# A change to a kernel

A Trainium2 kernel in raw Bass. Each change is traced through the code before it is run; then its result is given, and at the end why.

## The inputs

From the reference program:

~~~python
kernel_name = 'mk_seq_postln_d2_jaxref_r8_ea76f7'
~~~

The reference program's inputs, by name, type and shape:

~~~text
L0_attn_inputs: float32 [4, 512, 128]
L0_attn_ln_gamma: float32 [128]
L0_attn_ln_beta: float32 [128]
L0_attn_Wq: float32 [16, 16]
L0_attn_bq: float32 [16]
L0_attn_Wk: float32 [16, 16]
L0_attn_bk: float32 [16]
L0_attn_Wv: float32 [16, 16]
L0_attn_bv: float32 [16]
L0_attn_Wp: float32 [16, 16]
L0_attn_u_bias: float32 [8, 16]
L0_attn_v_bias: float32 [8, 16]
L0_attn_Wo: float32 [128, 128]
L0_attn_bo: float32 [128]
L0_ffn_rms_w: float32 [128]
L0_ffn_gate_w: float32 [8, 128]
L0_ffn_W1: float32 [8, 128, 512]
L0_ffn_b1: float32 [8, 512]
L0_ffn_W2: float32 [8, 512, 128]
L0_ffn_b2: float32 [8, 128]
L1_attn_W_in: float32 [128, 512]
L1_attn_b_in: float32 [512]
L1_attn_conv_w: float32 [256, 1, 3]
L1_attn_conv_b: float32 [256]
L1_attn_Wa: float32 [256, 256]
L1_attn_ba: float32 [256]
L1_attn_Wb: float32 [256, 256]
L1_attn_bb: float32 [256]
L1_attn_Wc: float32 [256, 256]
L1_attn_bc: float32 [256]
L1_attn_Wo: float32 [256, 128]
L1_attn_bo: float32 [128]
L1_attn_gamma: float32 [128]
L1_attn_beta: float32 [128]
L1_ffn_router_w: float32 [128, 14]
L1_ffn_w1: float32 [14, 128, 256]
L1_ffn_b1: float32 [14, 256]
L1_ffn_w2: float32 [14, 256, 128]
L1_ffn_b2: float32 [14, 128]
~~~

## The kernel

This version passes the check below. Parts that the changes do not touch are left out, as marked.

~~~python
from contextlib import ExitStack
import numpy as np
import concourse.bass as bass
from concourse import mybir
from concourse.alu_op_type import AluOpType as ALU
F32 = mybir.dt.float32
I32 = mybir.dt.int32
U32 = mybir.dt.uint32
ACT = mybir.ActivationFunctionType
AX = mybir.AxisListType
P = 128
B, S, D = 4, 512, 128
TB = S // P
NTOK = B * TB
H, DH = 8, 16
HG = 4
NG = H // HG
SCALE = float(D) ** -0.5
E0, F0 = 8, 512
E1, F1 = 14, 256
INNER = 256
NC = INNER // P
RING = 3
HP = 32
STEPS = B * NG * 2 * TB
DW = D + 1
REGION = B * S
def slot_tiles(experts):
    most = (B * S + experts * (P - 1)) // P
    return -(-most // RING) * RING
NT0, NT1 = slot_tiles(E0), slot_tiles(E1)
WW0 = F0 + F0 + F0 // P + D
WW1 = F1 + F1 + F1 // P + D
def columns(fields):
    at, out = 0, {}
    for name, width in fields:
        out[name] = (at, width)
        at += width
    return out, at
FIELDS_A = [("ident", P), ("tri", P), ("wq", P), ("wk0", P), ("wk1", P), ("wv", 2 * D), ("m1_0", P), ("m2_0", P),
# ... lines 41 to 43 left out
FIELDS_T = [("cos0", S), ("cos1", S), ("sin0", S), ("sin1", S), ("ka0", S), ("ka1", S), ("kb0", S), ("kb1", S)]
FIELDS_E = [("upper", P), ("ones", P), ("rms", D), ("gate", E0),
            ("rev0", NTOK * E0), ("thr0", NTOK * E0), ("slot0", NT0 * E0)]
FIELDS_R = [("bo1", D), ("gamma1", 1), ("beta1", 1), ("win", 2 * INNER), ("bin", 2 * NC), ("cw", NC * 3), ("cb", NC),
# ... lines 48 to 50 left out
FIELDS_B = FIELDS_E + FIELDS_R
COL_A, WIDE_A = columns(FIELDS_A)
COL_T, WIDE_T = columns(FIELDS_T)
COL_B, WIDE_B = columns(FIELDS_E)
COL_R, WIDE_R = columns(FIELDS_R)
def plan_attention():
    jobs, plan = [], []
    def put(event):
        if event[0] == "job":
            jobs.append(event[1:])
            plan.append(("job", len(jobs) - 1))
        else:
            plan.append(event)
    per = NG * 2 * TB
    later = {}
    def at(step, *events):
        later.setdefault(step, []).extend(events)
# ... lines 68 to 80 left out
        first = 3 if b == 1 else 0
# ... lines 82 to 126 left out
def plan_after_experts(l, steps_of=lambda b: [("normed", b)]):
    plan = [("sum", 0)]
    for b in range(1, B + 1):
        if b < B:
            plan.append(("sum", b))
        plan += steps_of(b - 1)
    return plan
def plan_recurrence():
    return [
        ("sum", 0), ("sum", 1), ("z", 0), ("turn", 0), ("in", 0), ("normed", 0), ("z", 1), ("turn", 1), ("sum", 2),
        ("conv", 0), ("sc", 0), ("sg", 0), ("in", 1), ("u", 0), ("z", 2), ("turn", 2), ("conv", 1), ("sc", 1), ("sg", 1),
        ("gate", 0, 0), ("normed", 1), ("u", 1), ("sum", 3), ("gate", 0, 1), ("scan", 0, 0), ("normed", 2), ("z", 3),
        ("in", 2), ("sg", 2), ("scan", 0, 1), ("turn", 3), ("conv", 2), ("gate", 1, 0), ("sc", 2), ("u", 2), ("out", 0),
        ("gate", 1, 1), ("scan", 1, 0), ("x3", 0), ("router", 0), ("normed", 3), ("in", 3), ("sg", 3), ("conv", 3),
        ("scan", 1, 1), ("logits", 0), ("gate", 2, 0), ("sc", 3), ("u", 3), ("rank", 0), ("scatter", 0), ("out", 1),
        ("gate", 2, 1), ("scan", 2, 0), ("x3", 1), ("router", 1), ("scan", 2, 1), ("logits", 1), ("gate", 3, 0),
        ("rank", 1), ("scatter", 1), ("out", 2), ("gate", 3, 1), ("scan", 3, 0), ("x3", 2), ("router", 2),
        ("scan", 3, 1), ("logits", 2), ("rank", 2), ("out", 3), ("scatter", 2), ("x3", 3), ("router", 3), ("logits", 3),
        ("rank", 3), ("scatter", 3)]
def build(nc, x_in, ca_in, ct_in, cb_in, wp0_in, wp1_in, out):
# ... lines 147 to 159 left out
    xs = [nc.dram_tensor(f"regions_{l}", ((E + 1) * REGION, DW), F32, kind="Internal").ap() for l, E in ((0, E0), (1, E1))]
    ys = [nc.dram_tensor(f"returned_{l}", (B * S, D), F32, kind="Internal").ap() for l in range(2)]
    x_view = x_in.rearrange("b (t p) d -> p (b t) d", p=P)
    out_view = out.rearrange("b (t p) d -> p (b t) d", p=P)
    with ExitStack() as ctx:
        def sb(name, shape, dt=F32):
            return ctx.enter_context(nc.sbuf_tensor(name, shape, dt))
        def sem(name):
            return ctx.enter_context(nc.semaphore(name))
        banks = ctx.enter_context(nc.psum_tensor("banks", [P, 8, 512], F32))
        bank = [banks[:, i, :] for i in range(8)]
        ca = sb("ca", [P, WIDE_A])
        cb = sb("cb", [P, WIDE_B])
        def A(name, rows=slice(None)):
            at, w = COL_A[name]
            return ca[rows, at:at + w]
        def C(name, a=0, n=None, rows=slice(None)):
            at, w = COL_B[name]
            return cb[rows, at + a:at + a + (w - a if n is None else n)]
        QW = S + 1
        WW = max(WW0, WW1)
        ATT1 = WIDE_T + 6 * NG * S + 2 * NG * QW
        arena1 = sb("arena1", [P, max(ATT1, E1 * WW1 + RING * WW)])
        ct = arena1[:, 0:WIDE_T]
        at = WIDE_T
        def by_batch(width):
            nonlocal at
            v = arena1[:, at:at + 2 * NG * width].rearrange("p (r g q) -> p r g q", r=2, g=NG)
            at += 2 * NG * width
            return v
        ka, kb, qb, qa = by_batch(S), by_batch(S), by_batch(S), by_batch(QW)
        wp1 = arena1[:, 0:E1 * WW1]
        wbuf = arena1[:, E1 * WW1:E1 * WW1 + RING * WW].rearrange("p (r w) -> p r w", r=RING)
        def T(name):
            at, w = COL_T[name]
            return ct[:, at:at + w]
        REC = NC * 2 * 7 * S
        ATT2 = 2 * TB * H * HP + TB * HG * P + 3 * S
        arena2 = sb("arena2", [P, max(E0 * WW0 + ATT2, REC)])
        wp0 = arena2[:, 0:E0 * WW0]
        att = arena2[:, E0 * WW0:E0 * WW0 + ATT2]
        arena3 = sb("arena3", [P, 2 * 2 * TB * S])
        probT = arena3[:, :].rearrange("p (r j t q) -> p r j t q", r=2, j=HG, t=TB)
        cr2 = arena3[:, 0:WIDE_R]
        def R(name, a=0, n=None, rows=slice(None)):
            at, w = COL_R[name]
            return cr2[rows, at + a:at + a + (w - a if n is None else n)]
# ... lines 207 to 226 left out
        yb = work[:, RING * F0:RING * (F0 + D)].rearrange("p (r d) -> p r d", r=RING)
# ... lines 228 to 243 left out
        mva = sb("mva", [P, 2, NTOK, 2])
        rstda = sb("rstda", [P, 2, NTOK])
        half = sb("half", [P, NTOK])
        xnT2 = sb("xnT2", [P, S])
        zeros = sb("zeros", [P, DW])
        lg = sb("lg", [P, NTOK * E1])
        assert WIDE_R + RING * DW <= 4 * TB * S
        pick = sb("pick", [P, TB * E1])
        each = TB + 1
        own_flat, upto_flat, run = (sb(n, [P, E1 * each]) for n in ("own", "upto_tile", "run"))
        own_, upto_tile = (v[:, :].rearrange("p (e i) -> p e i", i=each) for v in (own_flat, upto_flat))
        sm = sb("sm", [P, 6, NTOK])
        pos = sb("pos", [P, NTOK], I32)
        rowsum = sb("rowsum", [P, 1])
        tab = sb("tab", [1, 4, NT1])
        offs = sb("offs", [1, NT1], I32)
        rows_at = sb("rows_at", [1, NT1], I32)
        back = sb("back", [P, NT1], I32)
        xt = arena3[:, 4 * TB * S - RING * DW:4 * TB * S].rearrange("p (r d) -> p r d", r=RING)
        xTs = t2[:, 0:RING * P].rearrange("p (r q) -> p r q", r=RING)
        rec_at = [0]
        def rec(*dims):
            n = int(np.prod(dims))
            v = arena2[:, rec_at[0]:rec_at[0] + n]
            rec_at[0] += n
            names = "abc"[:len(dims)]
            return v.rearrange(f"p ({' '.join(names)}) -> p {' '.join(names)}", **{k: d for k, d in zip(names, dims)})
        pj, cv, sg, uu, ga, gb, gc = (rec(2, NC, S) for _ in range(7))
        xns = (xnT[:, 0:S], t2[:, :])
        assert rec_at[0] <= REC
        s_x = [sem(f"s_xin{k}") for k in range(2)]
        s_ca = sem("s_ca")
        s_ct = sem("s_ct")
        s_cb = sem("s_cb")
        s_w0 = sem("s_w0")
        s_w1 = sem("s_w1")
        s_zs = [sem(f"s_zs{l}") for l in range(2)]
        s_ids = sem("s_ids")
        s_pick = [sem(f"s_pick{l}") for l in range(2)]
        s_pos = [sem(f"s_pos{l}") for l in range(2)]
        s_tab = [sem(f"s_tab{l}") for l in range(2)]
        s_back = [sem(f"s_back{l}") for l in range(2)]
# ... lines 286 to 312 left out
        s_cr = sem("s_cr")
        s_wo = sem("s_wo")
        s_var = sem("s_var")
        s_rte = sem("s_rte")
        s_disp = [sem(f"s_disp{l}") for l in range(2)]
        s_gath = [[sem(f"s_gath{l}_{b}") for b in range(B)] for l in range(2)]
        s_xload = [[sem(f"s_xload{l}_{r}") for r in range(RING)] for l in range(2)]
        s_ystore = [[sem(f"s_ystore{l}_{r}") for r in range(RING)] for l in range(2)]
        s_xT = [sem(f"s_xT{l}") for l in range(2)]
        s_xTs = [sem(f"s_xTs{l}") for l in range(2)]
        s_wb = [sem(f"s_wb{l}") for l in range(2)]
        s_h = [sem(f"s_h{l}") for l in range(2)]
        s_act = [sem(f"s_act{l}") for l in range(2)]
        s_y = [sem(f"s_y{l}") for l in range(2)]
        s_yb = [sem(f"s_yb{l}") for l in range(2)]
# ... lines 328 to 332 left out
        def free6(e):
            held = event6[turn[e] - 2]
            return (s_copied, copied[held]) if held in copied else (s_took, took[held])
# ... lines 336 to 352 left out
        DA, PT, CTX, JOB = bank[4], bank[5], bank[6], bank[7]
        NHALF = STEPS // TB
        def place_of_step(s):
            m, u = divmod(s, 2 * TB)
            return m // NG, m % NG, s // TB, u // 2, 2 * (u % 2)
# ... lines 358 to 362 left out
        for j in jobs:
            e = "a" if j[0] in by_act else "d"
            n_of[e] += 1
            done.append((s_outa if e == "a" else s_outd, n_of[e]))
        def after(name, *where):
            return done[number[(name, *where)]]
        block = ctx.enter_context(nc.Block())
        @block.sync
        def _(eng):
# ... lines 372 to 377 left out
            for l, E in ((0, E0), (1, E1)):
                for k in range(E + 1):
                    eng.dma_start(xs[l][k * REGION:(k + 1) * REGION, :].rearrange("(t p) d -> p t d", p=P),
                                  zeros[:, :].unsqueeze(1).broadcast_to([P, NTOK, DW])).then_inc(s_zs[l], 16)
                if l == 0:
                    eng.dma_start(wp0, wp0_in[:, :]).then_inc(s_w0, 16)
            def expert_rows(l, E, nt):
                def load(m, r):
                    at_row = eng.value_load(rows_at[0:1, bass.ds(m, 1)], min_val=0, max_val=(E + 1) * REGION - P)
                    eng.dma_start(xt[:, r, :], xs[l][bass.ds(at_row, P), :]).then_inc(s_xload[l][r], 16)
                def again(m, r):
                    eng.wait_ge(s_xT[l], m - RING + 1)
                    eng.wait_ge(s_back[l], m - RING + 1)
                    load(m, r)
                eng.wait_ge(s_disp[l], 16 * NTOK)
                eng.wait_ge(s_tab[l], 2)
                for m in range(2 * RING):
                    (again if m >= RING else load)(m, m % RING)
                with eng.Fori(2, nt // RING) as it:
                    for r in range(RING):
                        again(it * RING + r, r)
                for r in range(RING):
                    eng.wait_ge(s_ystore[l][r], 16 * (nt // RING))
                for b in range(B):
                    eng.dma_start(xa[:, b * TB:(b + 1) * TB, :],
                                  ys[l][b * S:(b + 1) * S, :].rearrange("(t p) d -> p t d", p=P)).then_inc(s_gath[l][b], 16)
            eng.wait_ge(s_pv, NHALF * TB)
            eng.dma_start(cr2, cb_in[:, WIDE_B:WIDE_B + WIDE_R]).then_inc(s_cr, 16)
            eng.wait_ge(s_xbo, B)
            expert_rows(0, E0, NT0)
            eng.wait_ge(*after("rank", B - 1))
            eng.dma_start(wp1, wp1_in[:, :]).then_inc(s_w1, 16)
            expert_rows(1, E1, NT1)
            for b in range(B):
                eng.wait_ge(s_fin, TB * (b + 1))
                eng.dma_start(out_view[:, b * TB:(b + 1) * TB, :], xc[:, b * TB:(b + 1) * TB, :]).then_inc(s_store, 16)
            eng.wait_ge(s_store, 16 * B)
        @block.gpsimd
        def _(eng):
# ... lines 417 to 424 left out
            steps = [0]
            def rsqrt(var, dst, width, scale, eps, need):
                eng.wait_ge(*need)
                if steps[0]:
                    eng.wait_ge(s_gstep, steps[0])
                eng.tensor_scalar(dst, var, scale, eps, ALU.mult, ALU.add).then_inc(s_gstep, 1)
                steps[0] += 1
                eng.wait_ge(s_gstep, steps[0])
                eng.tensor_tensor(dst, dst, half[:, 0:width], ALU.pow).then_inc(s_pow, 1)
            def scatter(l, b, rows_from):
                eng.wait_ge(s_zs[l], 16 * ((E0, E1)[l] + 1))
                eng.wait_ge(s_pos[l], b + 1)
                for t in range(b * TB, (b + 1) * TB):
                    eng.indirect_dma_start(xs[l][:, :], bass.IndirectOffsetOnAxis(ap=pos[:, t:t + 1], axis=0),
                                           rows_from[:, t, :], None).then_inc(s_disp[l], 16)
            for e in plan:
                kind, b = e[0], e[1]
# ... lines 442 to 470 left out
                elif kind == "q" and b:
# ... lines 472 to 477 left out
                    eng.wait_ge(s_qs, 3 * n + 1)
                    eng.tensor_scalar(t3[:, :], qa[:, r, g, 1:QW], A("pmask")[:, 0:1], None, ALU.mult).then_inc(s_qs, 1)
                    eng.tensor_scalar(qb[:, r, g, :], qa[:, r, g, 0:S], A("pmask")[:, 1:2], None, ALU.mult)\
                       .then_inc(s_qs, 1)
                    eng.wait_ge(s_qs, 3 * n + 3)
                    eng.tensor_tensor(qb[:, r, g, :], qb[:, r, g, :], t3[:, :], ALU.add).then_inc(s_q, 1)
                elif kind == "delta":
                    m, i = e[1], e[2]
                    b, g = divmod(m, NG)
                    eng.wait_ge(*after("corr", b))
                    if m:
                        eng.wait_ge(s_fixed, 8 * (m - 1) + 2 * i + 2)
# ... lines 490 to 515 left out
            def results(l, nt):
                def tokens(m, r, turn):
                    eng.wait_ge(s_xload[l][r], 16 * (turn + 1))
                    eng.tensor_copy(back[:, m:m + 1], xt[:, r, D:DW].bitcast(I32)).then_inc(s_back[l], 1)
                def store(m, r):
                    eng.wait_ge(s_yb[l], m + 1)
                    eng.wait_ge(s_back[l], m + 1)
                    eng.indirect_dma_start(ys[l][:, :], bass.IndirectOffsetOnAxis(ap=back[:, m:m + 1], axis=0),
                                           yb[:, r, :], None, bounds_check=B * S - 1, oob_is_err=False)\
                       .then_inc(s_ystore[l][r], 16)
                for m in range(nt):
                    tokens(m, m % RING, m // RING)
                    if m >= 2:
                        store(m - 2, (m - 2) % RING)
                for m in (nt - 2, nt - 1):
                    store(m, m % RING)
            def deviations(l, kind, b, k):
                tiles = slice(b * TB, (b + 1) * TB)
                rsqrt(mva[:, k, tiles, 1], rstda[:, k, tiles], TB, 1.0, 1e-5, (s_var, nvar + place_of[(l, kind, b)]))
            def both_deviations(b):
                tiles = slice(b * TB, (b + 1) * TB)
                eng.wait_ge(s_var, nvar + place_of[(0, "sum", b)])
                eng.wait_ge(s_gstep, steps[0])
                eng.tensor_scalar(rstda[:, 0, tiles], mva[:, 0, tiles, 1], 1.0, 1e-5, ALU.mult, ALU.add).then_inc(s_gstep, 1)
                eng.tensor_scalar(rstda[:, 1, tiles], mva[:, 0, tiles, 1], 1.0 + 1e-5, 1e-10, ALU.mult, ALU.add)\
                   .then_inc(s_gstep, 1)
                steps[0] += 2
                eng.wait_ge(s_gstep, steps[0])
                eng.tensor_tensor(rstda[:, :, tiles], rstda[:, :, tiles],
                                  half[:, 0:2 * TB].rearrange("p (k t) -> p k t", k=2), ALU.pow).then_inc(s_pow, 1)
# ... lines 546 to 572 left out
        def _(eng):
            for kind, *w in plan:
                if kind == "exp":
# ... lines 576 to 578 left out
                    if s >= 2:
                        eng.wait_ge(s_pT, 2 * (s - 2) + jj + 1)
                    eng.activation(prob[:, r, :], bank[r], ACT.Exp, bias=nmax[:, s % 2, jj:jj + 1]).then_inc(s_exp, 1)
                elif kind == "turn":
                    s, jj = w
# ... lines 584 to 613 left out
            def router_exp(l, E):
                eng.wait_ge(s_pick[l], B)
                eng.activation(lg[:, 0:NTOK * E], lg[:, 0:NTOK * E], ACT.Exp).then_inc(s_rte, 1)
            def experts(l, nt, F, func):
                CH = F // P
                def tile(m, r, first):
                    eng.wait_ge(s_h[l], m + 1)
                    if not first:
                        eng.wait_ge(s_y[l], m - (RING - 1))
                    for c in range(CH):
                        eng.activation(hT[:, r, c * P:(c + 1) * P], bank[r][:, c * P:(c + 1) * P], func,
                                       bias=wbuf[:, r, 2 * F + c:2 * F + c + 1]).then_inc(s_act[l], 1)
                for m in range(2 * RING):
                    tile(m, m % RING, m < RING)
                with eng.Fori(2, nt // RING) as it:
                    for r in range(RING):
                        tile(it * RING + r, r, False)
            router_exp(0, E0)
            experts(0, NT0, F0, ACT.Silu)
            for kind, b, *half_of in middle:
                r = b % 2
                if kind == "turn":
                    eng.wait_ge(s_cr, 16)
                    eng.wait_ge(s_turn, turn[("turn", b)])
                    if b >= 2:
                        eng.wait_ge(s_rp, 2 * NC * (b - 1))
                    eng.activation(xns[r], bank[6], ACT.Identity, bias=R("beta1"), scale=R("gamma1")).then_inc(s_copied, 1)
                elif kind == "in":
                    eng.wait_ge(s_cwb, NC)
                    for c in range(NC):
                        eng.wait_ge(s_rp, 2 * NC * b + c + 1)
                        if b >= 2:
                            eng.wait_ge(s_uf, NC * (b - 2) + c + 1)
                        eng.activation(pj[:, r, c, :], bank[c], ACT.Identity, bias=R("bin", c, 1)).then_inc(s_rpe, 1)
                        eng.activation(cv[:, r, c, :], bank[c], ACT.Identity, bias=cwb[:, c:c + 1],
                                       scale=R("cw", 3 * c + 2, 1)).then_inc(s_rpe, 1)
# ... lines 650 to 656 left out
                elif kind == "sc":
                    for c in range(NC):
                        eng.wait_ge(s_conv, NC * b + c + 1)
                        eng.activation(pj[:, r, c, :], cv[:, r, c, :], ACT.Sigmoid, bias=R("cb", c, 1)).then_inc(s_rs, 1)
                elif kind == "gate":
                    c = half_of[0]
                    for q, (dst, f, bias) in enumerate(((gb, ACT.Sigmoid, "bb"), (ga, ACT.Sigmoid, "ba"),
# ... lines 664 to 666 left out
                        if b >= 2:
                            eng.wait_ge(*((s_scan, NC * (b - 2) + c + 1), (s_ro, b - 1), (s_cy, NC * (b - 2) + c + 1))[q])
                        eng.activation(dst[:, r, c, :], bank[4 + v % 2], f, bias=R(bias, c, 1)).then_inc(s_ract, 1)
                elif kind == "router":
                    eng.wait_ge(s_turn, turn[(kind, b)])
# ... lines 672 to 677 left out
        def _(eng):
            ident = A("ident")
            eng.wait_ge(s_ca, 16)
            def warm(n, into):
                for _ in range(n):
                    eng.matmul(into, ident, ca[:, 0:512], start=True, stop=True)
            def ranks(l, b, into):
                E = (E0, E1)[l]
                into_te = into[:, 0:TB * E].rearrange("p (t e) -> p t e", t=TB)
                eng.wait_ge(s_pick[l], b + 1)
                eng.matmul(into_te, C("upper"), own_[:, 0:E, 1:TB + 1].rearrange("p e t -> p t e"), start=True, stop=False)
                mm = eng.matmul(into_te, C("ones"), upto_tile[:, 0:E, 0:TB].rearrange("p e t -> p t e"),
                                start=False, stop=True)
                if b == B - 1:
                    mm = eng.matmul(into[:, TB * E:(TB + 1) * E], C("ones"), upto_tile[:, 0:E, TB], start=True, stop=True)
                return mm
            used = {}
            for kind, *w in plan:
# ... lines 696 to 712 left out
                    def diagonal(jj):
                        rows = slice(HP * (j0 + jj), HP * (j0 + jj + 1))
                        return eng.matmul(DA[:, jj * P:(jj + 1) * P], qa[rows, r, g, mine], ka[rows, r, g, mine],
                                          start=True, stop=True)
                    def before(jj):
                        rows = slice(HP * (j0 + jj), HP * (j0 + jj + 1))
                        if i:
                            eng.matmul(bank[2 * (s % 2) + jj][:, 0:split], qa[rows, r, g, mine], ka[rows, r, g, 0:split],
                                       start=True, stop=True)
                    def behind(jj):
                        rows = slice(HP * (j0 + jj), HP * (j0 + jj + 1))
                        eng.matmul(bank[2 * (s % 2) + jj][:, split:S], qb[rows, r, g, mine], kb[rows, r, g, split:S],
                                   start=True, stop=True)
# ... lines 726 to 755 left out
                elif kind == "job":
# ... lines 757 to 802 left out
                    elif name == "corr":
                        eng.wait_ge(*after("zT", a[0]))
                        eng.wait_ge(*after("bias", 0))
                        eng.wait_ge(s_set, 4)
                        for t in range(TB):
# ... lines 808 to 813 left out
                    elif name == "cxT":
                        eng.wait_ge(*after("ctxT", NG * a[0] + NG - 1))
                        for t in range(TB):
                            mm = eng.transpose(bk[:, t * P:(t + 1) * P], cxq[:, t, :], ident)
                    elif name == "out":
                        eng.wait_ge(*after("cxT", a[0]))
                        eng.wait_ge(s_wo, 1)
                        for t in range(TB):
# ... lines 822 to 827 left out
                    elif name == "logits":
                        eng.wait_ge(*after("xT", a[0]))
                        eng.wait_ge(s_cb, 16)
                        for t in range(TB):
# ... lines 832 to 839 left out
            def experts(l, nt, F):
                CH = F // P
                def transpose(m, r, it):
                    eng.wait_ge(s_xload[l][r], (it + 1) * 16)
                    if not (isinstance(m, int) and m == 0):
                        eng.wait_ge(s_xTs[l], m)
                    eng.transpose(bank[6][:, 0:P], xt[:, r, 0:D], ident).then_inc(s_xT[l], 1)
                def hidden(m, r, first):
                    eng.wait_ge(s_xTs[l], m + 1)
                    eng.wait_ge(s_wb[l], m + 1)
                    if not first:
                        eng.wait_ge(s_act[l], (m - (RING - 1)) * CH)
                    for c in range(CH):
                        mm = eng.matmul(bank[r][:, c * P:(c + 1) * P], wbuf[:, r, c * P:(c + 1) * P], xTs[:, r, :],
                                        start=True, stop=True)
                    mm.then_inc(s_h[l], 1)
                def result(m, r, first):
                    eng.wait_ge(s_act[l], (m + 1) * CH)
                    if not first:
                        eng.wait_ge(s_yb[l], m - (RING - 1))
                    for c in range(CH):
                        mm = eng.matmul(bank[3 + r][:, 0:D], hT[:, r, c * P:(c + 1) * P],
                                        wbuf[:, r, F + c * D:F + (c + 1) * D], start=(c == 0), stop=(c == CH - 1))
                    mm.then_inc(s_y[l], 1)
                for m in range(2 * RING):
                    transpose(m, m % RING, m // RING)
                    if m >= 1:
                        hidden(m - 1, (m - 1) % RING, m - 1 < RING)
                    if m >= 2:
                        result(m - 2, (m - 2) % RING, m - 2 < RING)
                with eng.Fori(2, nt // RING) as it:
                    for r in range(RING):
                        transpose(it * RING + r, r, it)
                        hidden(it * RING + (r - 1), (r - 1) % RING, False)
                        result(it * RING + (r - 2), (r - 2) % RING, False)
                hidden(nt - 1, RING - 1, False)
                result(nt - 2, RING - 2, False)
                result(nt - 1, RING - 1, False)
            experts(0, NT0, F0)
            for kind, b, *half_of in middle:
                r = b % 2
                if (kind, b) in turn and turn[(kind, b)] > 1:
                    eng.wait_ge(*free6((kind, b)))
                if kind == "turn":
# ... lines 884 to 934 left out
        def _(eng):
            last = [None]
            tally = {}
            def count(s):
                tally[s.name] = tally.get(s.name, 0) + 1
                last[0] = (s, tally[s.name])
                return s
            def own():
                eng.wait_ge(*last[0])
# ... lines 944 to 953 left out
            def stats(rows, half_, sem_out):
                own()
                for t in range(TB):
                    eng.bn_stats(st[:, t, :], rows(t)).then_inc(count(s_v), 1)
                own()
                for t in range(TB):
                    eng.bn_aggr(mv[:, half_, t, :], st[:, t, :]).then_inc(count(sem_out if t == TB - 1 else s_v), 1)
            def by_tile(v, E):
                return v.rearrange("p (t e) -> p t e", e=E)
            def over_e(v, E):
                return v.unsqueeze(2).broadcast_to([P, TB, E])
            top, total, best, place = sm[:, 0, 0:TB], sm[:, 1, :], sm[:, 2, 0:TB], sm[:, 3, 0:TB]
            def choose(l, b, logits, freed):
                E = (E0, E1)[l]
                N = TB * E
                K = (C, R)[l]
# ... lines 970 to 989 left out
            def put_in_place(l, b, found, freed):
                E = (E0, E1)[l]
                N = TB * E
                own()
                eng.tensor_tensor(by_tile(pick[:, 0:N], E), by_tile(found[:, 0:N], E),
                                  own_[:, 0:E, 1:TB + 1].rearrange("p e t -> p t e"), ALU.mult).then_inc(count(freed), 1)
                own()
                eng.tensor_reduce(place, by_tile(pick[:, 0:N], E), AX.X, ALU.add).then_inc(count(s_v), 1)
                own()
                eng.scalar_tensor_tensor(out=pos[:, b * TB:(b + 1) * TB], in0=best, scalar=float(REGION), in1=place,
                                         op0=ALU.mult, op1=ALU.add).then_inc(count(s_pos[l]), 1)
                if b < B - 1:
                    eng.tensor_copy(own_[:, 0:E, 0:1], upto_tile[:, 0:E, TB:TB + 1]).then_inc(count(s_v), 1)
            def tabulate(l, totals, nt, width):
                E = (E0, E1)[l]
                K = (C, R)[l]
                first = slice(0, 1)
                ntile, upto = sm[0:1, 4, 0:E], sm[0:1, 5, 0:E]
                tex, before, rest, region = (tab[:, i, 0:nt] for i in range(4))
                over = t1[0:1, 0:E * NTOK].rearrange("p (e i) -> p e i", e=E)
                slots = t1[0:1, 0:nt * E].rearrange("p (m e) -> p m e", e=E)
                held = t3[0:1, 0:nt * E].rearrange("p (m e) -> p m e", e=E)
                number_of = K(f"slot{l}", rows=first).rearrange("p (m e) -> p m e", e=E)
                own()
                eng.tensor_tensor(over, totals.unsqueeze(2).broadcast_to([1, E, NTOK]),
                                  K(f"thr{l}", rows=first).rearrange("p (e i) -> p e i", e=E), ALU.is_gt)\
                   .then_inc(count(s_v), 1)
                own()
                eng.tensor_reduce(ntile, over, AX.X, ALU.add).then_inc(count(s_v), 1)
                own()
                eng.tensor_tensor_scan(upto, C("ones", 0, E, rows=first), ntile, 0.0, ALU.mult, ALU.add)\
                   .then_inc(count(s_v), 1)
                own()
                eng.tensor_tensor(slots, upto.unsqueeze(1).broadcast_to([1, nt, E]), number_of, ALU.is_le)\
                   .then_inc(count(s_v), 1)
                own()
                eng.tensor_reduce(tex, slots, AX.X, ALU.add).then_inc(count(s_v), 1)
                eng.tensor_tensor(held, slots, ntile.unsqueeze(1).broadcast_to([1, nt, E]), ALU.mult)\
                   .then_inc(count(s_v), 1)
                own()
                eng.tensor_scalar(offs[:, 0:nt], tex, float(E - 1), float(width), ALU.min, ALU.mult)\
                   .then_inc(count(s_tab[l]), 1)
                eng.tensor_scalar(region, tex, float(-REGION), float(E * REGION), ALU.mult, ALU.add).then_inc(count(s_v), 1)
                eng.tensor_reduce(before, held, AX.X, ALU.add).then_inc(count(s_v), 1)
                own()
                eng.tensor_tensor(rest, number_of[:, :, 0], before, ALU.subtract).then_inc(count(s_v), 1)
                own()
                eng.scalar_tensor_tensor(out=rows_at[:, 0:nt], in0=rest, scalar=float(P), in1=region,
                                         op0=ALU.mult, op1=ALU.add).then_inc(count(s_tab[l]), 1)
            def gates(l, E):
                own()
                eng.wait_ge(s_rte, l + 1)
                eng.tensor_reduce(total, lg[:, 0:NTOK * E].rearrange("p (i e) -> p i e", e=E), AX.X, ALU.add)\
                   .then_inc(count(s_v), 1)
                own()
                eng.reciprocal(sm[:, 4, :], total).then_inc(count(s_v), 1)
                own()
# ... lines 1047 to 1189 left out
                        b = a[0]
                        eng.wait_ge(s_cb, 16)
                        choose(0, b, bk[:, 0:TB * E0], s_outd)
                    elif name == "rank":
                        put_in_place(0, a[0], bk, s_outd)
            def experts(l, nt, F, width, wp):
                def fetch(m, r, first):
                    off = eng.value_load(offs[0:1, bass.ds(m, 1)], min_val=0, max_val=((E0, E1)[l] - 1) * width)
                    if not first:
                        eng.wait_ge(s_y[l], m - (RING - 1))
                        eng.wait_ge(s_yb[l], m - (RING - 1))
                    eng.tensor_copy(wbuf[:, r, 0:width], wp[:, bass.ds(off, width)]).then_inc(s_wb[l], 1)
                def turned(m, r, first):
                    eng.wait_ge(s_xT[l], m + 1)
                    if not first:
                        eng.wait_ge(s_h[l], m - (RING - 1))
                    eng.tensor_copy(xTs[:, r, :], bank[6][:, 0:P]).then_inc(s_xTs[l], 1)
                def result(m, r, turn, first):
                    eng.wait_ge(s_y[l], m + 1)
                    if not first:
                        eng.wait_ge(s_ystore[l][r], turn * 16)
                    eng.wait_ge(s_wb[l], m + 1)
                    eng.tensor_tensor(yb[:, r, :], bank[3 + r][:, 0:D], wbuf[:, r, 2 * F + F // P:width], ALU.add)\
                       .then_inc(s_yb[l], 1)
                eng.wait_ge(*((s_w0, 16), (s_w1, 16))[l])
                for m in range(2 * RING):
                    fetch(m, m % RING, m < RING)
                    turned(m, m % RING, m < RING)
                    if m >= 2:
                        result(m - 2, (m - 2) % RING, (m - 2) // RING, m - 2 < RING)
                with eng.Fori(2, nt // RING) as it:
                    for r in range(RING):
                        fetch(it * RING + r, r, False)
                        turned(it * RING + r, r, False)
                        result(it * RING + (r - 2), (r - 2) % RING, it if r == 2 else it - 1, False)
                for m in range(nt - 2, nt):
                    result(m, m % RING, m // RING, False)
                last[0] = (s_yb[l], nt)
            def stats_of(rows, k, tiles):
                own()
                for t in tiles:
                    eng.bn_stats(sta[:, t, :], rows[:, t, :]).then_inc(count(s_v), 1)
                own()
                for t in tiles:
                    eng.bn_aggr(mva[:, k, t, :], sta[:, t, :]).then_inc(count(s_var if t == tiles[-1] else s_v), 1)
            def normed_of(dst, rows, k, tiles, sem_each, stat=0):
                own()
                for t in tiles:
                    eng.tensor_scalar(dst(t), rows[:, t, :], mva[:, stat, t, 0:1], rstda[:, k, t:t + 1],
                                      ALU.subtract, ALU.mult).then_inc(count(sem_each), 1)
            def returned(l, b, tiles):
                eng.wait_ge(s_gath[l][b], 16)
                own()
                for t in tiles:
                    eng.scalar_tensor_tensor(out=xc[:, t, :], in0=xa[:, t, :], scalar=sm[:, 4, t:t + 1],
                                             in1=xb[:, t, :], op0=ALU.mult, op1=ALU.add).then_inc(count(s_v), 1)
                stats_of(xc, 0, tiles)
# ... lines 1247 to 1253 left out
            for kind, b, *half_of in middle:
# ... lines 1255 to 1266 left out
                elif kind == "conv":
                    for c in range(NC):
                        eng.wait_ge(s_rpe, 2 * (NC * b + c) + 2)
                        own()
                        for k in (1, 0):
                            late = 2 - k
                            eng.scalar_tensor_tensor(out=cv[:, r, c, late:S], in0=pj[:, r, c, 0:S - late],
                                                     scalar=R("cw", 3 * c + k, 1), in1=cv[:, r, c, late:S],
                                                     op0=ALU.mult, op1=ALU.add)\
                               .then_inc(count(s_v if k else s_conv), 1)
                            own()
                elif kind == "u":
# ... lines 1279 to 1305 left out
                    choose(1, b, bank[6][:, 0:TB * E1], s_took)
                elif kind == "rank":
                    eng.wait_ge(s_turn, turn[(kind, b)])
                    put_in_place(1, b, bank[6], s_took)
            tabulate(1, bank[6][0:1, TB * E1:(TB + 1) * E1], NT1, WW1)
            gates(1, E1)
            experts(1, NT1, F1, WW1, wp1)
            for kind, b in final:
                tiles = range(b * TB, (b + 1) * TB)
                if kind == "sum":
                    returned(1, b, tiles)
                elif kind == "normed":
                    eng.wait_ge(s_pow, npow + place_of[(1, "sum", b)])
                    normed_of(lambda t: xc[:, t, :], xc, 0, tiles, s_fin)
def kernel(**inputs):
# ... lines 1321 to 1326 left out
    k = np.arange(S, dtype=np.float64)
    def diagonal(w, transposed=False):
        m = np.zeros((P, P), f32)
        for h in range(H):
            m[h * DH:(h + 1) * DH, h * DH:(h + 1) * DH] = w.T if transposed else w
        return m
    def column(v):
        return np.reshape(v, (-1, 1))
    def across(v):
        return np.broadcast_to(np.reshape(v, (1, -1)), (P, v.size))
    fa = {"ident": eye, "tri": np.tril(np.ones((P, P), f32)), "wq": diagonal(a["L0_attn_Wq"]),
          "wp": diagonal(a["L0_attn_Wp"]),
          "gamma": column(a["L0_attn_ln_gamma"]), "beta": column(a["L0_attn_ln_beta"]),
          "bq": column(np.tile(a["L0_attn_bq"], H)), "v": column(a["L0_attn_v_bias"]),
# ... lines 1341 to 1382 left out
    def chunks(w, n):
        return w.reshape(n, P, -1).transpose(1, 0, 2).reshape(P, -1)
# ... lines 1385 to 1392 left out
    for l, (E, nt) in enumerate(((E0, NT0), (E1, NT1))):
        fb[f"rev{l}"] = across(np.tile(np.arange(E, 0, -1), NTOK))
        fb[f"run{l}"] = across(np.tile(np.arange(NTOK) > 0, E))
        fb[f"thr{l}"] = across(np.tile(P * np.arange(NTOK), E))
        fb[f"slot{l}"] = across(np.repeat(np.arange(nt), E))
    def packed(fields, values):
        return np.concatenate([np.asarray(values[n], f32).reshape(P, w) for n, w in fields], axis=1)
    def experts(w1, b1, w2, b2):
        E, _, F = w1.shape
        return np.concatenate([w1.transpose(1, 0, 2), w2.reshape(E, F // P, P, D).transpose(2, 0, 1, 3).reshape(P, E, -1),
                               b1.reshape(E, F // P, P).transpose(2, 0, 1), np.broadcast_to(b2[None], (P, E, D))],
                              axis=2).reshape(P, -1)
# ... lines 1405 to 1409 left out
    args = [nc.dram_tensor(n + "_in", v.shape, F32, kind="ExternalInput").ap() for n, v in arrays.items()]
    args.append(nc.dram_tensor("out", (B, S, D), F32, kind="ExternalOutput").ap())
# ... lines 1412 to 1415 left out
~~~

## The check

Each version is built for the chip and then run in the instruction-level simulator with its race detector on. The run must end, and the outputs must be finite and agree with the reference within bounds. A version can fail by a data race, a semaphore race, a deadlock, NaN or inf, wrong values, a read of memory that it has not written, or a refusal by the build. The simulator fills memory that was never written with NaN and refuses most reads of bytes that still belong to an earlier tile.

## Change 1, to the kernel above

~~~diff
--- before.py
+++ after.py
@@ -179,7 +179,7 @@
         QW = S + 1
         WW = max(WW0, WW1)
         ATT1 = WIDE_T + 6 * NG * S + 2 * NG * QW
-        arena1 = sb("arena1", [P, max(ATT1, E1 * WW1 + RING * WW)])
+        arena1 = sb("arena1", [P, max(ATT1, 2 * RING * WW1 + RING * WW)])
         ct = arena1[:, 0:WIDE_T]
         at = WIDE_T
         def by_batch(width):
@@ -188,8 +188,8 @@
             at += 2 * NG * width
             return v
         ka, kb, qb, qa = by_batch(S), by_batch(S), by_batch(S), by_batch(QW)
-        wp1 = arena1[:, 0:E1 * WW1]
-        wbuf = arena1[:, E1 * WW1:E1 * WW1 + RING * WW].rearrange("p (r w) -> p r w", r=RING)
+        wlate = arena1[:, 0:2 * RING * WW1].rearrange("p (r w) -> p r w", r=2 * RING)
+        wbuf = arena1[:, 2 * RING * WW1:2 * RING * WW1 + RING * WW].rearrange("p (r w) -> p r w", r=RING)
         def T(name):
             at, w = COL_T[name]
             return ct[:, at:at + w]
@@ -247,7 +247,7 @@
         xnT2 = sb("xnT2", [P, S])
         zeros = sb("zeros", [P, DW])
         lg = sb("lg", [P, NTOK * E1])
-        assert WIDE_R + RING * DW <= 4 * TB * S
+        assert WIDE_R + 2 * RING * DW <= 4 * TB * S
         pick = sb("pick", [P, TB * E1])
         each = TB + 1
         own_flat, upto_flat, run = (sb(n, [P, E1 * each]) for n in ("own", "upto_tile", "run"))
@@ -259,7 +259,7 @@
         offs = sb("offs", [1, NT1], I32)
         rows_at = sb("rows_at", [1, NT1], I32)
         back = sb("back", [P, NT1], I32)
-        xt = arena3[:, 4 * TB * S - RING * DW:4 * TB * S].rearrange("p (r d) -> p r d", r=RING)
+        xt = arena3[:, 4 * TB * S - 2 * RING * DW:4 * TB * S].rearrange("p (r d) -> p r d", r=2 * RING)
         xTs = t2[:, 0:RING * P].rearrange("p (r q) -> p r q", r=RING)
         rec_at = [0]
         def rec(*dims):
@@ -276,7 +276,7 @@
         s_ct = sem("s_ct")
         s_cb = sem("s_cb")
         s_w0 = sem("s_w0")
-        s_w1 = sem("s_w1")
+        s_wload = [sem(f"s_wload{r}") for r in range(2 * RING)]
         s_zs = [sem(f"s_zs{l}") for l in range(2)]
         s_ids = sem("s_ids")
         s_pick = [sem(f"s_pick{l}") for l in range(2)]
@@ -316,7 +316,7 @@
         s_rte = sem("s_rte")
         s_disp = [sem(f"s_disp{l}") for l in range(2)]
         s_gath = [[sem(f"s_gath{l}_{b}") for b in range(B)] for l in range(2)]
-        s_xload = [[sem(f"s_xload{l}_{r}") for r in range(RING)] for l in range(2)]
+        s_xload = [[sem(f"s_xload{l}_{r}") for r in range((l + 1) * RING)] for l in range(2)]
         s_ystore = [[sem(f"s_ystore{l}_{r}") for r in range(RING)] for l in range(2)]
         s_xT = [sem(f"s_xT{l}") for l in range(2)]
         s_xTs = [sem(f"s_xTs{l}") for l in range(2)]
@@ -389,13 +389,27 @@
                     eng.wait_ge(s_xT[l], m - RING + 1)
                     eng.wait_ge(s_back[l], m - RING + 1)
                     load(m, r)
+                def both(m, r):
+                    off = eng.value_load(offs[0:1, bass.ds(m, 1)], min_val=0, max_val=(E1 - 1) * WW1)
+                    eng.dma_start(wlate[:, r, :], wp1_in[:, bass.ds(off, WW1)]).then_inc(s_wload[r], 16)
+                    load(m, r)
+                eng.wait_ge(s_tab[l], 2)
                 eng.wait_ge(s_disp[l], 16 * NTOK)
-                eng.wait_ge(s_tab[l], 2)
-                for m in range(2 * RING):
+                if l:
+                    for m in range(2 * RING):
+                        both(m, m)
+                    with eng.Fori(1, nt // (2 * RING)) as it:
+                        for r in range(2 * RING):
+                            m = it * 2 * RING + r
+                            eng.wait_ge(s_yb[l], m - 2 * RING + 1)
+                            eng.wait_ge(s_back[l], m - 2 * RING + 1)
+                            both(m, r)
+                for m in range(0 if l else 2 * RING):
                     (again if m >= RING else load)(m, m % RING)
-                with eng.Fori(2, nt // RING) as it:
-                    for r in range(RING):
-                        again(it * RING + r, r)
+                if not l:
+                    with eng.Fori(2, nt // RING) as it:
+                        for r in range(RING):
+                            again(it * RING + r, r)
                 for r in range(RING):
                     eng.wait_ge(s_ystore[l][r], 16 * (nt // RING))
                 for b in range(B):
@@ -405,8 +419,6 @@
             eng.dma_start(cr2, cb_in[:, WIDE_B:WIDE_B + WIDE_R]).then_inc(s_cr, 16)
             eng.wait_ge(s_xbo, B)
             expert_rows(0, E0, NT0)
-            eng.wait_ge(*after("rank", B - 1))
-            eng.dma_start(wp1, wp1_in[:, :]).then_inc(s_w1, 16)
             expert_rows(1, E1, NT1)
             for b in range(B):
                 eng.wait_ge(s_fin, TB * (b + 1))
@@ -524,7 +536,8 @@
                                            yb[:, r, :], None, bounds_check=B * S - 1, oob_is_err=False)\
                        .then_inc(s_ystore[l][r], 16)
                 for m in range(nt):
-                    tokens(m, m % RING, m // RING)
+                    k = (l + 1) * RING
+                    tokens(m, m % k, m // k)
                     if m >= 2:
                         store(m - 2, (m - 2) % RING)
                 for m in (nt - 2, nt - 1):
@@ -621,13 +634,18 @@
                     if not first:
                         eng.wait_ge(s_y[l], m - (RING - 1))
                     for c in range(CH):
+                        held = wlate[:, m % (2 * RING), :] if l else wbuf[:, r, :]
                         eng.activation(hT[:, r, c * P:(c + 1) * P], bank[r][:, c * P:(c + 1) * P], func,
-                                       bias=wbuf[:, r, 2 * F + c:2 * F + c + 1]).then_inc(s_act[l], 1)
-                for m in range(2 * RING):
-                    tile(m, m % RING, m < RING)
-                with eng.Fori(2, nt // RING) as it:
-                    for r in range(RING):
-                        tile(it * RING + r, r, False)
+                                       bias=held[:, 2 * F + c:2 * F + c + 1]).then_inc(s_act[l], 1)
+                if l:
+                    for m in range(nt):
+                        tile(m, m % RING, m < RING)
+                else:
+                    for m in range(2 * RING):
+                        tile(m, m % RING, m < RING)
+                    with eng.Fori(2, nt // RING) as it:
+                        for r in range(RING):
+                            tile(it * RING + r, r, False)
             router_exp(0, E0)
             experts(0, NT0, F0, ACT.Silu)
             for kind, b, *half_of in middle:
@@ -846,35 +864,48 @@
                     eng.transpose(bank[6][:, 0:P], xt[:, r, 0:D], ident).then_inc(s_xT[l], 1)
                 def hidden(m, r, first):
                     eng.wait_ge(s_xTs[l], m + 1)
-                    eng.wait_ge(s_wb[l], m + 1)
+                    if l:
+                        eng.wait_ge(s_wload[m % (2 * RING)], 16 * (m // (2 * RING) + 1))
+                    else:
+                        eng.wait_ge(s_wb[l], m + 1)
                     if not first:
                         eng.wait_ge(s_act[l], (m - (RING - 1)) * CH)
+                    held = wlate[:, m % (2 * RING), :] if l else wbuf[:, r, :]
                     for c in range(CH):
-                        mm = eng.matmul(bank[r][:, c * P:(c + 1) * P], wbuf[:, r, c * P:(c + 1) * P], xTs[:, r, :],
+                        mm = eng.matmul(bank[r][:, c * P:(c + 1) * P], held[:, c * P:(c + 1) * P], xTs[:, r, :],
                                         start=True, stop=True)
                     mm.then_inc(s_h[l], 1)
                 def result(m, r, first):
                     eng.wait_ge(s_act[l], (m + 1) * CH)
                     if not first:
                         eng.wait_ge(s_yb[l], m - (RING - 1))
+                    held = wlate[:, m % (2 * RING), :] if l else wbuf[:, r, :]
                     for c in range(CH):
                         mm = eng.matmul(bank[3 + r][:, 0:D], hT[:, r, c * P:(c + 1) * P],
-                                        wbuf[:, r, F + c * D:F + (c + 1) * D], start=(c == 0), stop=(c == CH - 1))
+                                        held[:, F + c * D:F + (c + 1) * D], start=(c == 0), stop=(c == CH - 1))
                     mm.then_inc(s_y[l], 1)
-                for m in range(2 * RING):
-                    transpose(m, m % RING, m // RING)
-                    if m >= 1:
-                        hidden(m - 1, (m - 1) % RING, m - 1 < RING)
-                    if m >= 2:
-                        result(m - 2, (m - 2) % RING, m - 2 < RING)
-                with eng.Fori(2, nt // RING) as it:
-                    for r in range(RING):
-                        transpose(it * RING + r, r, it)
-                        hidden(it * RING + (r - 1), (r - 1) % RING, False)
-                        result(it * RING + (r - 2), (r - 2) % RING, False)
-                hidden(nt - 1, RING - 1, False)
-                result(nt - 2, RING - 2, False)
-                result(nt - 1, RING - 1, False)
+                if l:
+                    for m in range(nt):
+                        transpose(m, m % (2 * RING), m // (2 * RING))
+                        if m >= 1:
+                            hidden(m - 1, (m - 1) % RING, m - 1 < RING)
+                        if m >= 2:
+                            result(m - 2, (m - 2) % RING, m - 2 < RING)
+                else:
+                    for m in range(2 * RING):
+                        transpose(m, m % RING, m // RING)
+                        if m >= 1:
+                            hidden(m - 1, (m - 1) % RING, m - 1 < RING)
+                        if m >= 2:
+                            result(m - 2, (m - 2) % RING, m - 2 < RING)
+                    with eng.Fori(2, nt // RING) as it:
+                        for r in range(RING):
+                            transpose(it * RING + r, r, it)
+                            hidden(it * RING + (r - 1), (r - 1) % RING, False)
+                            result(it * RING + (r - 2), (r - 2) % RING, False)
+                hidden(nt - 1, (nt - 1) % RING, False)
+                result(nt - 2, (nt - 2) % RING, False)
+                result(nt - 1, (nt - 1) % RING, False)
             experts(0, NT0, F0)
             for kind, b, *half_of in middle:
                 r = b % 2
@@ -1193,9 +1224,10 @@
                     elif name == "rank":
                         put_in_place(0, a[0], bk, s_outd)
             def experts(l, nt, F, width, wp):
-                def fetch(m, r, first):
-                    off = eng.value_load(offs[0:1, bass.ds(m, 1)], min_val=0, max_val=((E0, E1)[l] - 1) * width)
-                    if not first:
+                def place(m):
+                    return eng.value_load(offs[0:1, m:m + 1], min_val=0, max_val=((E0, E1)[l] - 1) * width)
+                def fetch(m, r, off):
+                    if m >= RING:
                         eng.wait_ge(s_y[l], m - (RING - 1))
                         eng.wait_ge(s_yb[l], m - (RING - 1))
                     eng.tensor_copy(wbuf[:, r, 0:width], wp[:, bass.ds(off, width)]).then_inc(s_wb[l], 1)
@@ -1208,20 +1240,22 @@
                     eng.wait_ge(s_y[l], m + 1)
                     if not first:
                         eng.wait_ge(s_ystore[l][r], turn * 16)
-                    eng.wait_ge(s_wb[l], m + 1)
-                    eng.tensor_tensor(yb[:, r, :], bank[3 + r][:, 0:D], wbuf[:, r, 2 * F + F // P:width], ALU.add)\
+                    if not l:
+                        eng.wait_ge(s_wb[l], m + 1)
+                    held = wlate[:, m % (2 * RING), :] if l else wbuf[:, r, :]
+                    eng.tensor_tensor(yb[:, r, :], bank[3 + r][:, 0:D], held[:, 2 * F + F // P:width], ALU.add)\
                        .then_inc(s_yb[l], 1)
-                eng.wait_ge(*((s_w0, 16), (s_w1, 16))[l])
-                for m in range(2 * RING):
-                    fetch(m, m % RING, m < RING)
+                if not l:
+                    eng.wait_ge(s_w0, 16)
+                    off = place(0)
+                for m in range(nt):
+                    if not l:
+                        fetch(m, m % RING, off)
+                    if not l and m + 1 < nt:
+                        off = place(m + 1)
                     turned(m, m % RING, m < RING)
                     if m >= 2:
                         result(m - 2, (m - 2) % RING, (m - 2) // RING, m - 2 < RING)
-                with eng.Fori(2, nt // RING) as it:
-                    for r in range(RING):
-                        fetch(it * RING + r, r, False)
-                        turned(it * RING + r, r, False)
-                        result(it * RING + (r - 2), (r - 2) % RING, it if r == 2 else it - 1, False)
                 for m in range(nt - 2, nt):
                     result(m, m % RING, m // RING, False)
                 last[0] = (s_yb[l], nt)
@@ -1309,7 +1343,7 @@
                     put_in_place(1, b, bank[6], s_took)
             tabulate(1, bank[6][0:1, TB * E1:(TB + 1) * E1], NT1, WW1)
             gates(1, E1)
-            experts(1, NT1, F1, WW1, wp1)
+            experts(1, NT1, F1, WW1, None)
             for kind, b in final:
                 tiles = range(b * TB, (b + 1) * TB)
                 if kind == "sum":
~~~

### Trace

1. Hunks in order.
- `arena1` sizing: `E1 * WW1` becomes `2 * RING * WW1`; `wp1` is replaced by six slots `wlate` at 0; `wbuf` moves down.
- `xt` in `arena3` grows from three slots to six, and the assert follows.
- `s_w1` is removed, `s_wload[0..5]` is added, and `s_xload[1]` has six members.
- Sync: `both` loads weights and rows for l=1; `s_tab` is waited before `s_disp`; the `wp1` load and its `after("rank", B - 1)` wait are removed.
- GpSimd: `tokens` uses slot `m % k`, with k = 3 or 6.
- ScalarE, TensorE: l=1 is unrolled and reads `wlate`.
- VectorE: `place`/`fetch` apply to l=0 only; the loop is fully unrolled; `s_w1` and the l=1 `s_wb` wait are gone; the last call passes `None`.

2. Constants. NT0: (2048 + 8·127)//128 = 23, rounded to 24. NT1: (2048 + 14·127)//128 = 29, rounded to 30. WW0 = 512+512+4+128 = 1156; WW1 = 256+256+2+128 = 642. `nt // (2 * RING)` for l=1 is 30/6 = 5 with no remainder, so `Fori(1, 5)` plus the six static loads covers 0..29. Every tile is loaded.

3. Arena layout. ATT1 = 4096 + 6144 + 2052 = 12292 columns. The old second term was 8988 + 3468 = 12456; the new one is 3852 + 3468 = 7320. The arena becomes 12292 wide, which is smaller, and all views fit. `wlate` is 0..3852 and `wbuf` 3852..7320, disjoint.

4. Does the moved `wbuf` now overwrite live attention data? It used to lie over the end of `qb` and over `qa`; now it lies over the tail of `ct` (kb1), all of `ka` (4096..6144) and part of `kb` (6144..8192). The first writer is VectorE `fetch(0, ...)` for l=0, which comes after `tabulate(0, ...)`. That needs the ranks of all four batches, which need the logits, which TensorE issues after the attention output. TensorE completes matmuls in program order, so its `ka`/`kb` reads are over by then. The table reads that built `ka`, `kb` and `qa` precede those matmuls through the semaphores on their products. Lines 207 to 226 are left out, and an alias of `arena1` there cannot be seen; the printed views show none that lives on.

5. `wlate` first write: sync, after `eng.wait_ge(s_tab[l], 2)` with l=1. At that point sync has also passed every `s_ystore[0]` wait. The `ct` columns are long dead, and the recurrence buffers made by `rec` are in `arena2`. The removed `after("rank", B - 1)` wait is implied, since it concerned the layer 0 rank, which precedes `s_tab[0]`.

6. `xt`: 4·TB·S = 8192; six slots take 774, so 7418..8192. l=0 uses 7418..7805 and l=1 all six. `probT` is dead after `eng.wait_ge(s_pv, NHALF * TB)`. `cr2` is kept apart by the assert; its width is partly in left-out lines, but the assert tests it. Reuse of slots 0..2 by l=1 without per-slot waits: sync waited for all layer 0 stores, each behind `s_yb[0]` and `s_back[0]`, hence behind the transposes and token copies. That closes the first trip.

7. Offsets. `both` reads `offs[0:1, m]` and `rows_at[0:1, m]`. `tabulate` increments `s_tab[l]` once on `offs` and once on `rows_at`, so 2 means both. `max_val=(E1 - 1) * WW1` = 8346, and 8346 + 642 = 8988, the width of `wp1_in`. The source is DRAM and the destination SBUF, legal for a DMA from sync. Layer 1's overwrite of `offs` and `rows_at` comes after `returned(0, b, ...)` waited for `s_gath[0]`, which sync issues after all of its layer 0 loads. The swap of the `s_tab` and `s_disp` waits is harmless: both still precede the first load.

8. Sync slots, l=1. m=6, r=0: waits `s_yb >= 1` and `s_back >= 1`. m=17, r=5: both >= 12, so tile 11, the previous occupant, is finished. m=29, r=5: >= 24, tile 23. `s_yb` for tile m-6 marks VectorE's read of the output bias as complete. It stands behind `s_y` (second matmul), which stands behind `s_act >= (m+1)*CH` (both ScalarE bias reads), which stands behind `s_h` (first matmul) and the transpose. The GpSimd token read is covered by `s_back`. The dropped `s_xT` wait is therefore implied.

9. Can a wait on `s_wload[r]` be met by parts of two DMAs? The Trainium skill's DMA page warns that two in-flight DMAs sharing one semaphore can fill each other's count. Here each slot has its own semaphore, and the next DMA on it waits until the former tile was consumed. `hidden(13, 1)` waits `s_wload[1] >= 16*3`; slot 1's loads are m=1, 7, 13. The third cannot start before `s_yb >= 8`. The same holds for `s_xload[1][r]`: `transpose(13, 1, 2)` waits 48, and `tokens(13, 1, 2)` waits 48.

10. Deadlock around the six-deep ring? TensorE order at m=6: `transpose(6)`, `hidden(5)`, `result(4)`. `transpose(6)` needs load 6, which needs `s_yb >= 1`. VectorE issues `result(0)` in its trip m=2 after `turned(2)`, which uses only load 2; TensorE issued `result(0)` in trip 2. GpSimd at m=5 runs `store(3)` needing `s_yb >= 4`, reached in VectorE trip 5, using loads up to 5. Middle, m=15: load 15 needs `s_yb >= 10`, tile 9, given in trip 11. Last: `hidden(29)`, `result(28)`, `result(29)` follow `transpose(29)`; VectorE does `turned(29)`, `result(27)`, then 28 and 29. Everything waited for lies earlier.

11. TensorE/ScalarE slots remain rings of three for banks 0..2, banks 3..5, `hT`, `xTs`, `yb`. `hidden(3, 0)` waits `s_act >= 1*CH`; ScalarE `tile(3, 0)` waits `s_y >= 1`; VectorE `turned(3)` waits `s_h >= 1`; `result(3)` with turn 1 waits `s_ystore[0] >= 16`. `hidden` and `result` use `m % RING`, also in the final calls: (30-1)%3 = 2, (30-2)%3 = 1. Bank 6: `transpose(0)` skips `s_xTs`, but load 0 follows `s_tab[1] >= 2`, after the totals were read there.

12. Removed `s_wb[1]` wait in `hidden`: it also held TensorE behind `gates`. `s_xTs` comes from `turned`, which VectorE issues after `gates`, so that order persists; the weights themselves are covered by `s_wload`.

13. l=0 VectorE unrolled. Order is `fetch(m)`, `place(m+1)`, `turned(m)`, `result(m-2)`. `fetch(3)` waits `s_y >= 1` and `s_yb >= 1`, where `result(0)` was issued in trip 2. The turn (m-2)//3 equals the old `it if r == 2 else it - 1`: m=8 gives 2 = it, m=7 gives 1 = it-1. `place(0)` reads `offs` after `tabulate`; if `gates` follows as for l=1, its `own()` waits `s_tab[0] >= 2`, and the position of this read is unchanged. The copy before the prefetched value is already issued.

14. Symbolic m: for l=0, TensorE and ScalarE still run `Fori`; `m % (2 * RING)` sits only behind `if l`, where m is an int. Semaphores rise by eight (six new, three more `s_xload`, one removed). Value loads on sync and VectorE become more numerous; the Trainium skill does not say how many registers the builder grants, so no verdict rests on it.

15. Weighing. The riskiest access is the refill of `wlate[:, r, :]` while ScalarE, TensorE or VectorE might still read it; `eng.wait_ge(s_yb[l], m - 2 * RING + 1)` closes it through the chain in step 8. The second is `wbuf` over `ka`, closed by the data dependence through rank. No fault is found in the printed lines; remaining doubt lies in unseen aliases and builder register limits. The forecast is that the version passes.

Verdict before the run: it passes the check (chance of passing: 84 in 100).

### Result

The version passed the check. It also gave the right result on a Trainium2 chip.

## Why change 1 passed

A near version failed with a data race:

~~~text
RaceCondition: Single-core race (core 0)
WRITE(arena3) without proper synchronization with prior op READ(arena3) which is Pool instruction #258, but this WRITE is only synchronized with Pool instructions through #249. The current op is SDMA packets on HWDGE queue of SP (qSPDynamicHW) engines 0,1,2,3,4,5,6,7,8,9,10,11,12,13,14,15 (#72 on engine 0).
Prior Instruction I-1334 :  PL TensorCopy wait:S[s_xload1_0]>=16 out=[dt.int32@back_set:[[30, 128], [1, 1]]] in=[dt.int32@arena3_set+7546:[[8192, 128], [1, 1]]]  update:S[s_back1]++1
[cut]
~~~

From that version to this one:

~~~diff
--- before.py
+++ after.py
@@ -403,4 +403,5 @@
                             m = it * 2 * RING + r
                             eng.wait_ge(s_yb[l], m - 2 * RING + 1)
+                            eng.wait_ge(s_back[l], m - 2 * RING + 1)
                             both(m, r)
                 for m in range(0 if l else 2 * RING):
~~~

The place most easily broken is the refill of the six-slot `xt` ring in layer 1. Slot r has two kinds of reader: the TensorE transpose, and GpSimd's `tokens`, which copies `xt[:, r, D:DW]` into `back`.

`s_yb` covers the first reader through `s_y`, `s_act`, `s_h` and `s_xTs`. It does not cover `tokens` for the same tile. VectorE's `result` waits on GpSimd only through `s_ystore[l][r]`, which belongs to the tile three earlier, and for tiles 0 to 2 not at all. So `s_yb >= 1` says nothing of tile 0's token copy.

The line that keeps it right is `eng.wait_ge(s_back[l], m - 2 * RING + 1)`. The near version lacks exactly that line. Its message names the pair: a Pool TensorCopy read of `arena3` at 7546 = 7418 + 128 (slot 0, column D), waiting `s_xload1_0>=16` (tile 0) and raising `s_back1`, against a write from the SP queue synchronized only through Pool #249, short of #258. That write fits `both(6, 0)`, likely. The rule comes from the code and the message: a refill must be ordered after every reader of its slot. The parent kernel's `again` carried the same wait, `eng.wait_ge(s_back[l], m - RING + 1)`.

The trace in hindsight. The forecast was right. Step 8 decided it: it gave the consumer chain behind `s_yb` and said separately that "The GpSimd token read is covered by `s_back`", which is the protection the near version lacked. Step 15 named the weight refill behind `s_yb` as riskiest, while the near run broke on the row refill beside it. Step 4 left unseen aliases of `arena1` open, step 13 guessed where `gates(0, ...)` stands, and step 14 left register limits open; the pass on simulator and chip shows that none of these broke this kernel.

To carry over. When a DMA ring is deepened and its refill wait moves to a later stage's semaphore, list every engine that reads a slot and check that each one's read of that same tile lies behind a wait; a side reader such as GpSimd's token copy needs its own unless the semaphore waited for already stands behind that read.
